# A change to a kernel

A Trainium2 kernel in raw Bass. Each change is traced through the code before it is run; then its result is given, and at the end why.

## The kernel

This version passes the check below. Lines that stand in the diff are not repeated here, as marked.

~~~python
import concourse.bass as bass
# ... lines 2 to 7 stand in the diff
ACT = mybir.ActivationFunctionType
AX = mybir.AxisListType
class Tile:
    def __init__(self, loop, ahead):
        self.loop, self.ahead = loop, ahead
    def __add__(self, n):
        return Tile(self.loop, self.ahead + n)
    def __sub__(self, n):
        return Tile(self.loop, self.ahead - n)
    def times(self, each, more=0):
        if isinstance(self.loop, int):
            return (self.loop + self.ahead) * each + more
        return self.loop * each + (self.ahead * each + more)
    def odd(self):
        return (self.loop + self.ahead) % 2
    def below(self, n):
        return isinstance(self.loop, int) and self.loop + self.ahead < n
def afm_tower(nc, gnn, ids, tables, w1, b1, w2, b2, w3, attn_w, attn_b, out):
    P = 128
    B, D = gnn.shape
    F = len(tables)
    T = B // P
    K = (F - 1) // 2
    FX = F + K
    PAIRS = K * F
    HALF = PAIRS // 2
    GROUPS = 4
# ... lines 35 to 58 stand in the diff
            return ctx.enter_context(nc.sbuf_tensor(name, shape, dt))
        def pb(name, shape):
            return ctx.enter_context(nc.psum_tensor(name, shape, FP32))
        def sem(name):
            return ctx.enter_context(nc.semaphore(name))
        ids_all = sb("ids_all", [P, T, F], I32)
        ids_now = sb("ids_now", [P, F], I32)
        ids_seen = sb("ids_seen", [P, 1], I32)
# ... lines 67 to 92 stand in the diff
        neg_max = sb("neg_max", [P, 1])
# ... lines 94 to 111 stand in the diff
        s_zero = sem("dve_zeros_made")
        s_setup_t = sem("setup_transposed")
# ... lines 114 to 119 stand in the diff
        s_max = sem("max_ready")
        s_exp = sem("exp_ready")
        s_inv = sem("softmax_chain")
        s_attn = sem("attn_rows_ready")
        s_filled = {k: sem(f"{k}_filled") for k in ("attn_t", "fields", "mlp", "x_t")}
        s_emptied = {k: sem(f"{k}_emptied") for k in ("attn_t", "fields", "mlp", "x_t")}
        s_weighted = sem("weighted_ready")
# ... lines 127 to 133 stand in the diff
            with eng.Fori(0, T - 2) as loop:
                body(Tile(loop, 1), True, True)
            body(Tile(0, T - 1), True, False)
        @block.sync
        def _(sp):
            sp.dma_start(ids_all[:], ids.rearrange("(t p) f -> p t f", p=P)).then_inc(s_ids, 16)
            sp.dma_start(attn_w_rows, attn_w).then_inc(s_small, 16)
            sp.dma_start(gnn_rows, gnn.rearrange("(t p) a -> p t a", p=P)).then_inc(s_small, 16)
            sp.dma_start(attn_b_sb[:], attn_b.rearrange("(a n) -> a n", n=1), allow_slow_non_contiguous=True).then_inc(s_small, 16)
            sp.dma_start(w1_sb[:], w1.rearrange("(k p) n -> p k n", p=P)).then_inc(s_weights, 16)
            sp.dma_start(w2_sb[:], w2.rearrange("(k p) n -> p k n", p=P)).then_inc(s_weights, 16)
            sp.dma_start(w3_sb[:], w3.rearrange("(k p) n -> p (k n)", p=P), allow_slow_non_contiguous=True).then_inc(s_weights, 16)
            sp.dma_start(b1_sb[:], b1.rearrange("(m p) -> p m", p=P), allow_slow_non_contiguous=True).then_inc(s_weights, 16)
# ... lines 147 to 182 stand in the diff
                pool.wait_ge(s_ids_now, t.times(2, 1))
                nc.gpsimd.tensor_tensor(ids_seen[:], ids_now[:, 0:1], ids_now[:, 1:2], ALU.add).then_inc(s_ids_now, 1)
                for f in range(F):
                    nc.gpsimd.indirect_dma_start(
                        out=x_rows[:, f, :], out_offset=None, in_=tables[f],
                        in_offset=bass.IndirectOffsetOnAxis(ap=ids_now[:, f:f + 1], axis=0),
                    ).then_inc(s_gather, 16)
            pool.wait_ge(s_ids, 16)
            gather(Tile(0, 0), first=True)
            nc.gpsimd.memset(ident[:], 1.0).then_inc(s_const, 1)
            pool.wait_ge(s_const, 1)
            nc.gpsimd.affine_select(out=ident[:], in_=ident[:], compare_op=ALU.is_equal, fill=0.0, base=0,
                                    pattern=[[-1, P]], channel_multiplier=1).then_inc(s_const, 1)
            pool.wait_ge(s_const, 2)
            with pool.Fori(0, T - 1) as loop:
                gather(Tile(loop, 1))
        @block.scalar
        def _(act):
            def relus(t, s, j):
                act.wait_ge(s_hidden, t.times(P, s * GROUPS + j + 1))
# ... lines 203 to 210 stand in the diff
                nc.scalar.activation(dst, scores_v, ACT.Exp, bias=neg_max[:, 0:1],
# ... lines 212 to 252 stand in the diff
                part, sample, field = lo.ap
                lo = bass.AP(tensor=lo.tensor, offset=lo.offset, ap=[part, sample, [0, K], field])
                hi = x[:, :, 1:1 + F]
# ... lines 256 to 261 stand in the diff
                src = gnn_t[:, bass.ds(t.times(P), P)].rearrange("a (g s) -> a g s", g=GROUPS)
                nc.vector.tensor_scalar(dst, src, 1.0, None, ALU.mult).then_inc(s_blocks, 1)
            def row_max(t):
                dve.wait_ge(s_red, (t + 1).times(STEPS))
                nc.vector.tensor_reduce(neg_max[:, 0:1], scores_v, AX.XY, ALU.max, negate=True)\
                    .then_inc(s_max, 1)
            def attn(t):
                dve.wait_ge(s_exp, t.times(1, 1))
                nc.vector.reciprocal(inv_sum[:, 0:1], exp_sum[:, 0:1]).then_inc(s_inv, 1)
                dve.wait_ge(s_inv, t.times(2, 1))
                nc.vector.tensor_scalar(inv_par[:], parity[:], inv_sum[:, 0:1], None, ALU.mult)\
                    .then_inc(s_inv, 1)
                dve.wait_ge(s_inv, t.times(2, 2))
                for q in ODD:
                    first = attn_rows[:, q * FX + 1:q * FX + 2]
                    dst = bass.AP(tensor=first.tensor, offset=first.offset,
                                  ap=[first.ap[0], [1, K], [2 * FX + 1, F]])
# ... lines 279 to 370 stand in the diff
                    pe.wait_ge(s_exp, t.times(1))
                for h in range(2):
                    nc.tensor.matmul(scores[:, h, 0:HALF], zeros[:, 0:P], zeros[:], start=True, stop=False,
                                     skip_group_check=True)
            def reduce_step(t, s):
                if s == 0:
                    open_scores(t)
                    pe.wait_ge(s_blocks, t.times(1, 1))
                pe.wait_ge(s_fm, t.times(P, (s + 1) * GROUPS))
                for h in range(2):
                    for j in range(GROUPS):
                        at = j * PAIRS + h * HALF
                        last = nc.tensor.matmul(scores[32 * j:32 * j + 32, h, 0:HALF], gnn_blocks[:, j, s, :],
                                                fm[:, s % 2, at:at + HALF], start=False, stop=s == STEPS - 1,
# ... lines 385 to 483 stand in the diff
    from concourse import mybir as _mybir
    from concourse.bass_utils import run_bass_kernel_spmd as _run
    nc = _bacc.Bacc("TRN2", target_bir_lowering=False, num_devices=1)
    arrays = {}
    def given(name):
        a = _np.ascontiguousarray(inputs[name])
        arrays[f"in_{name}"] = a
        return nc.dram_tensor(f"in_{name}", a.shape, _mybir.dt.from_np(a.dtype), kind="ExternalInput").ap()
    fields = inputs["ids"].shape[1]
    args = [given("r_gnn_feature"), given("ids"), [given(f"tbl_{f}") for f in range(fields)]]
    args += [given(n) for n in ("W_top1", "b_top1", "W_top2", "b_top2", "W_top3", "L0_rec_attn_W", "L0_rec_attn_b")]
    out = nc.dram_tensor("out_y", (inputs["ids"].shape[0], 1), FP32, kind="ExternalOutput").ap()
    afm_tower(nc, *args, out)
    r = _run(nc, [arrays], core_ids=[0])
    return r.results[0]["out_y"]
~~~

## The check

Each version is built for the chip and then run in the instruction-level simulator with its race detector on. The run must end, and the outputs must be finite and agree with the reference within bounds. A version can fail by a data race, a semaphore race, a deadlock, NaN or inf, wrong values, a read of memory that it has not written, or a refusal by the build. The simulator fills memory that was never written with NaN and refuses most reads of bytes that still belong to an earlier tile.

## Change 1, to the kernel above

~~~diff
--- before.py
+++ after.py
@@ -2,6 +2,7 @@
 from concourse import mybir
 from contextlib import ExitStack
 FP32 = mybir.dt.float32
+FP32R = mybir.dt.float32r
 BF16 = mybir.dt.bfloat16
 I32 = mybir.dt.int32
 ALU = mybir.AluOpType
@@ -35,24 +36,32 @@
     STEPS = P // GROUPS
     H1, H2 = w1.shape[1], w2.shape[1]
     K1, M1, K2, M2 = w1.shape[0] // P, H1 // P, H2 and H1 // P, H2 // P
+    NATIVE = 1
+    SPLIT = GROUPS - NATIVE
     FB = 4
-    FCH = -(-F // FB)
-    YS = 8
+    FU = 2 * FB
+    FUNITS = -(-F // FU)
+    YB = 8
+    YS = 2 * YB
     YR = P // YS
+    FIELD_BUFS = 3
     ODD = range(2)
     jobs = {s: [] for s in range(STEPS)}
-    for c in range(FCH):
-        jobs[2 + c // 2].append(("attn_t", c))
-        jobs[STEPS - 3 - FCH + c].append(("x_t", c))
-    for r in range(YR):
-        jobs[7 + r // 2].append(("fields", r))
+    for c in range(FUNITS):
+        jobs[2 + c].append(("attn_t", c))
+        jobs[STEPS - 5 - FUNITS + c].append(("x_t", c))
+    for n in range(YR):
+        jobs[2 + FUNITS + n].append(("fields", n))
     for n in range(3):
-        jobs[15 + n + (n > 0)].append(("mlp", n))
-    bank_of, n = {}, 0
+        jobs[3 + FUNITS + YR + 2 * n].append(("mlp", n))
+    COUNT = {"attn_t": FUNITS, "fields": YR, "mlp": 3, "x_t": FUNITS}
+    RING = 3
+    units = []
     for s in range(STEPS):
-        for job in jobs[s]:
-            bank_of[job] = n % 2
-            n += 1
+        if s == STEPS - 1:
+            units += [None] * (-(len(units) + GROUPS) % RING)
+        units += [("sample", s * GROUPS + j) for j in range(GROUPS)] + jobs[s]
+    place = {u: n for n, u in enumerate(units) if u}
     ctx = ExitStack()
     with ctx:
         def sb(name, shape, dt=FP32):
@@ -67,26 +76,30 @@
         x_rows = sb("x_rows", [P, F, D])
         xt = sb("xt", [D, 2, P, FX])
         inner = sb("inner", [D, 2, GROUPS * PAIRS])
+        inner_hi = sb("inner_hi", [D, 2, SPLIT * PAIRS], FP32R)
+        inner_lo = sb("inner_lo", [D, 2, SPLIT * PAIRS], FP32R)
         fm = sb("fm", [P, 2, GROUPS * PAIRS])
         gnn_blocks = sb("gnn_blocks", [P, GROUPS, STEPS, STEPS])
-        x_fields = sb("x_fields", [P, P // 2, D])
+        x_fields = sb("x_fields", [P, FIELD_BUFS, YS // 2, D])
         attn_rows = sb("attn_rows", [P, F * 2 * FX])
         exp_rows = sb("exp_rows", [P, PAIRS])
         attn_t = sb("attn_t", [2 * FX, F, P])
-        weighted = sb("weighted", [D, 2, YS, F])
+        weighted = sb("weighted", [D, YS, F])
         w1_sb = sb("w1_sb", [P, K1, H1])
         w2_sb = sb("w2_sb", [P, K2, H2])
         w3_sb = sb("w3_sb", [P, M2])
         b1_sb = sb("b1_sb", [P, M1])
         b2_sb = sb("b2_sb", [P, M2])
         attn_wt = sb("attn_wt", [D, P])
+        attn_wt_hi = sb("attn_wt_hi", [D, P], FP32R)
+        attn_wt_lo = sb("attn_wt_lo", [D, P], FP32R)
         attn_b_sb = sb("attn_b_sb", [P, 1])
         gnn_t = sb("gnn_t", [P, B])
         pooled = sb("pooled", [D, P])
         pooled100 = sb("pooled100", [D, P])
         h1 = sb("h1", [P, M1, P])
         h2 = sb("h2", [P, M2, P])
-        y_row = sb("y_row", [1, B])
+        y_row = sb("y_row", [1, P])
         ident = sb("ident", [P, P])
         zeros = sb("zeros", [P, HALF], BF16)
         parity = sb("parity", [P, 2])
@@ -94,18 +107,19 @@
         exp_sum = sb("exp_sum", [P, 1])
         inv_sum = sb("inv_sum", [P, 1])
         inv_par = sb("inv_par", [P, 2])
-        gnn_rows = x_fields[:, 0:T, :]
-        attn_w_rows = x_fields[:, T, :]
-        hidden = [pb(f"hidden{i}", [P, 2, 512]) for i in range(2)]
+        gnn_rows = x_fields[:, 0, 0:T, :]
+        attn_w_rows = x_fields[:, 1, 0, :]
+        ring = [pb(f"ring{i}", [P, 2, 512]) for i in range(RING)]
         scores = pb("scores", [P, 2, 512])
-        side = [pb(f"side{i}", [P, 512]) for i in range(2)]
+        def banks(unit):
+            return ring[place[unit] % RING]
         scores_v = scores[:, :, 0:HALF]
         table_rows = nc.dram_tensor("x_dram", (B, F, D), FP32, kind="Internal").ap()
         s_ids = sem("ids_loaded")
         s_ids_now = sem("ids_now_copied")
         s_gather = sem("rows_gathered")
         s_store = sem("rows_stored")
-        s_fields = sem("fields_loaded")
+        s_fields = [sem(f"fields_loaded{i}") for i in range(FIELD_BUFS)]
         s_small = sem("small_inputs_loaded")
         s_weights = sem("mlp_weights_loaded")
         s_const = sem("constants_made")
@@ -114,6 +128,8 @@
         s_setup = sem("setup_copied")
         s_blocks = sem("gnn_blocks_written")
         s_inner = sem("inner_ready")
+        s_hi = sem("inner_hi_ready")
+        s_lo = sem("inner_lo_ready")
         s_hidden = sem("hidden_ready")
         s_fm = sem("fm_ready")
         s_red = sem("step_reduced")
@@ -127,7 +143,13 @@
         s_pooled = sem("pooled_summed")
         s_pooled100 = sem("pooled_scaled")
         s_out = sem("out_stored")
-        COUNT = {"attn_t": FCH, "fields": YR, "mlp": 3, "x_t": FCH}
+        def taken_out(t, unit):
+            kind, n = unit
+            if kind == "sample":
+                return s_fm, t.times(P, n + 1)
+            if kind == "fields":
+                return s_weighted, t.times(YR, n + 1)
+            return s_emptied[kind], t.times(COUNT[kind], n + 1)
         block = ctx.enter_context(nc.Block())
         def tiles(eng, body):
             body(Tile(0, 0), False, True)
@@ -147,36 +169,42 @@
             sp.dma_start(b2_sb[:], b2.rearrange("(m p) -> p m", p=P), allow_slow_non_contiguous=True).then_inc(s_weights, 16)
             def store_rows(t):
                 sp.wait_ge(s_gather, t.times(16 * F, 16 * F))
-                sp.wait_ge(s_small, 48)
                 sp.dma_start(table_rows[bass.ds(t.times(P), P), :, :], x_rows[:]).then_inc(s_store, 16)
-            def load_fields(t, first=False):
-                sp.wait_ge(s_store, t.times(16, 16))
-                if first:
-                    sp.wait_ge(s_setup, 3)
-                else:
-                    sp.wait_ge(s_filled["mlp"], t.times(3, -2))
-                rows = table_rows[bass.ds(t.times(P), P), :, :].rearrange("(s q) f d -> q f s d", q=2)
+            def load_fields(t, r):
+                rows = table_rows[bass.ds(t.times(P, r * YS), YS), :, :].rearrange("(s q) f d -> q f s d", q=2)
+                to = x_fields[:, r % FIELD_BUFS, :, :]
                 for q in ODD:
-                    sp.dma_start(x_fields[q * FX:q * FX + F], rows[q]).then_inc(s_fields, 16)
-                    sp.dma_start(x_fields[q * FX + F:(q + 1) * FX], rows[q, 0:K]).then_inc(s_fields, 16)
+                    sp.dma_start(to[q * FX:q * FX + F], rows[q]).then_inc(s_fields[r % FIELD_BUFS], 16)
+                    sp.dma_start(to[q * FX + F:(q + 1) * FX], rows[q, 0:K]).then_inc(s_fields[r % FIELD_BUFS], 16)
+            def after(t, store):
+                for r in range(YR):
+                    if r == 0:
+                        sp.wait_ge(s_store, t.times(16, 16))
+                    if r < FIELD_BUFS and not t.below(1):
+                        last = [n for n in range(YR) if n % FIELD_BUFS == r][-1]
+                        sp.wait_ge(s_filled["fields"], t.times(YR, last + 1 - YR))
+                    if r >= FIELD_BUFS:
+                        sp.wait_ge(s_filled["fields"], t.times(YR, r - FIELD_BUFS + 1))
+                    load_fields(t, r)
+                if store:
+                    store_rows(t + 2)
             store_rows(Tile(0, 0))
-            load_fields(Tile(0, 0), first=True)
             store_rows(Tile(0, 1))
-            with sp.Fori(0, T - 2) as loop:
-                load_fields(Tile(loop, 1))
-                store_rows(Tile(loop, 2))
-            load_fields(Tile(0, T - 1))
-            sp.wait_ge(s_emptied["mlp"], 3 * T)
-            sp.dma_start(out.rearrange("b n -> n b"), y_row[:]).then_inc(s_out, 16)
+            sp.wait_ge(s_setup, 3)
+            after(Tile(0, 0), True)
+            with sp.Fori(0, T - 3) as loop:
+                after(Tile(loop, 1), True)
+            after(Tile(0, T - 2), False)
+            after(Tile(0, T - 1), False)
             sp.wait_ge(s_store, 16 * T)
-            sp.wait_ge(s_out, 16)
+            sp.wait_ge(s_out, 16 * T)
         @block.gpsimd
         def _(pool):
             def gather(t, first=False):
                 if not first:
                     pool.wait_ge(s_ids_now, t.times(2))
                     pool.wait_ge(s_gather, t.times(16 * F))
-                    pool.wait_ge(s_filled["x_t"], t.times(FCH))
+                    pool.wait_ge(s_filled["x_t"], t.times(FUNITS))
                     pool.wait_ge(s_store, t.times(16))
                 nc.gpsimd.tensor_copy(ids_now[:], ids_all[:, bass.ds(t.times(1), 1), :].rearrange("p t f -> p (t f)"))\
                     .then_inc(s_ids_now, 1)
@@ -203,8 +231,13 @@
                 if j == 0 and not (s < 2 and t.below(1)):
                     act.wait_ge(s_red, t.times(STEPS, s - 1))
                 dst = fm[:, s % 2, j * PAIRS:(j + 1) * PAIRS].rearrange("p (h n) -> p h n", h=2)
-                nc.scalar.activation(dst, hidden[j % 2][:, :, 0:HALF], ACT.Relu,
+                nc.scalar.activation(dst, banks(("sample", s * GROUPS + j))[:, :, 0:HALF], ACT.Relu,
                                      bias=attn_b_sb[:, 0:1]).then_inc(s_fm, 1)
+            def round_inner(t, s):
+                act.wait_ge(s_inner, t.times(STEPS, s + 1))
+                if not (t.below(1) and s < 2):
+                    act.wait_ge(s_hidden, t.times(P, (s - 1) * GROUPS))
+                nc.scalar.copy(inner_hi[:, s % 2, :], inner[:, s % 2, NATIVE * PAIRS:]).then_inc(s_hi, 1)
             def exps(t):
                 act.wait_ge(s_max, t.times(1, 1))
                 dst = exp_rows[:].rearrange("p (h n) -> p h n", h=2)
@@ -212,41 +245,68 @@
                                      accum_out=exp_sum[:, 0:1]).then_inc(s_exp, 1)
             def evacuate(t, job):
                 kind, c = job
+                src = banks(job)
+                act.wait_ge(s_filled[kind], t.times(COUNT[kind], c + 1))
+                if kind in ("attn_t", "x_t"):
+                    n = min(FU, F - FU * c)
+                    h = -(-n // FB)
+                    src = src[:, 0:h, 0:min(n, FB) * P].rearrange("p h (f b) -> p (h f) b", b=P)
                 if kind == "attn_t":
-                    n = min(FB, F - FB * c)
-                    act.wait_ge(s_filled[kind], t.times(FCH, c + 1))
-                    nc.scalar.copy(attn_t[:, FB * c:FB * c + n, :],
-                                   side[bank_of[job]][0:2 * FX, 0:n * P].rearrange("p (f b) -> p f b", b=P))\
-                        .then_inc(s_emptied[kind], 1)
+                    last = nc.scalar.copy(attn_t[:, FU * c:FU * c + n, :], src[0:2 * FX])
+                if kind == "x_t":
+                    for at in (0, F)[:1 + (FU * c < K)]:
+                        dst = xt[:, bass.ds(t.odd(), 1), :, at + FU * c:at + FU * c + n]\
+                            .rearrange("d o b f -> d f (o b)")
+                        last = nc.scalar.copy(dst, src)
                 if kind == "mlp" and c < 2:
                     m, b, h = ((M1, b1_sb, h1), (M2, b2_sb, h2))[c]
-                    act.wait_ge(s_filled[kind], t.times(3, c + 1))
                     for i in range(m):
-                        last = nc.scalar.activation(h[:, i, :], side[bank_of[job]][:, i * P:(i + 1) * P],
+                        last = nc.scalar.activation(h[:, i, :], src[:, 0, i * P:(i + 1) * P],
                                                     ACT.Relu, bias=b[:, i:i + 1])
-                    last.then_inc(s_emptied[kind], 1)
+                if kind == "mlp" and c == 2:
+                    if not t.below(1):
+                        act.wait_ge(s_out, t.times(16))
+                    last = nc.scalar.copy(y_row[:], src[0:1, 0, 0:P])
+                last.then_inc(s_emptied[kind], 1)
+                if kind == "mlp" and c == 2:
+                    act.wait_ge(s_emptied[kind], t.times(3, 3))
+                    act.dma_start(out[bass.ds(t.times(P), P), :].rearrange("b n -> n b"), y_row[:]).then_inc(s_out, 16)
             def tile(t, before, behind):
                 for s in range(STEPS):
                     relus(t, s, 0)
                     if before and s == 1:
                         exps(t - 1)
-                    if before and s > 0:
-                        for job in jobs[s - 1]:
-                            evacuate(t - 1, job)
                     for j in range(1, GROUPS):
                         relus(t, s, j)
+                    if s < STEPS - 2:
+                        round_inner(t, s + 2)
+                    elif behind:
+                        round_inner(t + 1, s + 2 - STEPS)
+                    for job in jobs[s]:
+                        if job[0] == "x_t" and behind:
+                            evacuate(t + 1, job)
+                        if job[0] in ("attn_t", "mlp") and before:
+                            evacuate(t - 1, job)
             act.wait_ge(s_small, 48)
             act.wait_ge(s_weights, 80)
+            act.wait_ge(s_setup, 3)
+            nc.scalar.copy(attn_wt_hi[:], attn_wt[:]).then_inc(s_setup, 1)
+            for c in range(FUNITS):
+                evacuate(Tile(0, 0), ("x_t", c))
+            for s in range(2):
+                round_inner(Tile(0, 0), s)
             tiles(act, tile)
             exps(Tile(0, T - 1))
             for s in range(STEPS):
                 for job in jobs[s]:
-                    evacuate(Tile(0, T - 1), job)
+                    if job[0] in ("attn_t", "mlp"):
+                        evacuate(Tile(0, T - 1), job)
         @block.vector
         def _(dve):
             def product(t, s):
                 if not (t.below(1) and s < 2):
-                    dve.wait_ge(s_hidden, t.times(P, (s - 1) * GROUPS))
+                    dve.wait_ge(s_hidden, t.times(P, (s - 2) * GROUPS + NATIVE))
+                    dve.wait_ge(s_lo, t.times(STEPS, s - 1))
                 x = xt[:, bass.ds(t.odd(), 1), s:(GROUPS - 1) * STEPS + s + 1:STEPS, :]\
                     .rearrange("d o g f -> d (o g) f")
                 lo = x[:, :, 0:F]
@@ -256,6 +316,10 @@
                 hi = bass.AP(tensor=hi.tensor, offset=hi.offset, ap=[part, sample, [1, K], field])
                 dst = inner[:, s % 2, :].rearrange("d (g k f) -> d g k f", g=GROUPS, k=K)
                 nc.vector.tensor_tensor(dst, lo, hi, ALU.mult).then_inc(s_inner, 1)
+            def rest_of_inner(t, s):
+                dve.wait_ge(s_hi, t.times(STEPS, s + 1))
+                nc.vector.tensor_tensor(inner_lo[:, s % 2, :], inner[:, s % 2, NATIVE * PAIRS:],
+                                        inner_hi[:, s % 2, :].bitcast(FP32), ALU.subtract).then_inc(s_lo, 1)
             def gnn_block(t):
                 b = gnn_blocks[:].rearrange("a g s c -> a g (s c)")
                 dst = b[:, :, 0:(STEPS - 1) * (STEPS + 1) + 1:STEPS + 1]
@@ -279,92 +343,99 @@
                     last = nc.vector.tensor_scalar(dst, exp_rows[:].rearrange("p (k i) -> p k i", k=K),
                                                    inv_par[:, q:q + 1], None, ALU.mult)
                 last.then_inc(s_attn, 1)
-            def evacuate_x(t, c):
-                n = min(FB, F - FB * c)
-                dve.wait_ge(s_filled["x_t"], t.times(FCH, c + 1))
-                src = side[bank_of[("x_t", c)]][:, 0:n * P].rearrange("d (f b) -> d f b", b=P)
-                for at in (0, F)[:1 + (FB * c < K)]:
-                    dst = xt[:, bass.ds(t.odd(), 1), :, at + FB * c:at + FB * c + n]\
-                        .rearrange("d o b f -> d f (o b)")
-                    last = nc.vector.tensor_scalar(dst, src, 1.0, None, ALU.mult)
-                last.then_inc(s_emptied["x_t"], 1)
             def weigh(t, r):
-                w = weighted[:, r % 2, :, :]
                 dve.wait_ge(s_filled["fields"], t.times(YR, r + 1))
-                x = xt[:, bass.ds(t.odd(), 1), YS * r:YS * r + YS, 0:F].rearrange("d o b f -> d (o b) f")
-                y = side[bank_of[("fields", r)]][:, 0:YS * F].rearrange("d (b f) -> d b f", f=F)
+                x = xt[:, bass.ds(t.odd(), 1), YS * r:YS * r + YS, 0:F].rearrange("d o (h b) f -> d (o h) b f", h=2)
+                y = banks(("fields", r))[:, :, 0:YB * F].rearrange("d h (b f) -> d h b f", f=F)
+                w = weighted[:].rearrange("d (h b) f -> d h b f", h=2)
                 nc.vector.tensor_tensor(w, y, x, ALU.mult).then_inc(s_weighted, 1)
-                if r > 0:
-                    dve.wait_ge(s_pooled, t.times(YR, r))
                 dve.wait_ge(s_weighted, t.times(YR, r + 1))
-                nc.vector.tensor_reduce(pooled[:, YS * r:YS * r + YS], w, AX.X, ALU.add)\
+                nc.vector.tensor_reduce(pooled[:, YS * r:YS * r + YS], weighted[:], AX.X, ALU.add)\
                     .then_inc(s_pooled, 1)
+                dve.wait_ge(s_pooled, t.times(YR, r + 1))
                 if r == YR - 1:
-                    dve.wait_ge(s_pooled, t.times(YR, YR))
                     nc.vector.tensor_scalar(pooled100[:], pooled[:], 100.0, None, ALU.mult)\
                         .then_inc(s_pooled100, 1)
-            def evacuate(t, job):
-                kind, c = job
-                if kind == "fields":
-                    weigh(t, c)
-                if kind == "mlp" and c == 2:
-                    dve.wait_ge(s_filled[kind], t.times(3, 3))
-                    nc.vector.tensor_scalar(y_row[0:1, bass.ds(t.times(P), P)], side[bank_of[job]][0:1, 0:P],
-                                            1.0, None, ALU.mult).then_inc(s_emptied[kind], 1)
             def tile(t, before, behind):
                 for s in range(STEPS):
-                    if before and s == 0:
-                        row_max(t - 1)
-                        gnn_block(t)
+                    if s < STEPS - 1:
+                        rest_of_inner(t, s + 1)
+                    elif behind:
+                        rest_of_inner(t + 1, 0)
                     if s < STEPS - 2:
                         product(t, s + 2)
                     elif behind:
                         if s == STEPS - 2:
-                            dve.wait_ge(s_emptied["x_t"], (t + 2).times(FCH))
+                            dve.wait_ge(s_emptied["x_t"], (t + 2).times(FUNITS))
                         product(t + 1, s + 2 - STEPS)
+                    if before and s == 0:
+                        row_max(t - 1)
+                        gnn_block(t)
                     if before and s == 1:
                         attn(t - 1)
                     for job in jobs[s]:
-                        if job[0] == "x_t" and behind:
-                            evacuate_x(t + 1, job[1])
-                        if job[0] != "x_t" and before:
-                            evacuate(t - 1, job)
+                        if job[0] == "fields" and before:
+                            weigh(t - 1, job[1])
             nc.vector.memset(gnn_blocks[:], 0.0).then_inc(s_zero, 1)
             nc.vector.memset(attn_rows[:], 0.0).then_inc(s_zero, 1)
             nc.vector.memset(zeros[:], 0.0).then_inc(s_zero, 1)
             dve.wait_ge(s_const, 2)
             nc.vector.tensor_reduce(parity[:], ident[:].rearrange("p (n q) -> p q n", q=2), AX.X, ALU.add)\
                 .then_inc(s_zero, 1)
-            for n in range(2):
-                dve.wait_ge(s_setup_t, n + 1)
-                nc.vector.tensor_copy(gnn_t[:, n * 4 * P:(n + 1) * 4 * P], side[n][:]).then_inc(s_setup, 1)
-            dve.wait_ge(s_setup_t, 3)
-            nc.vector.tensor_copy(attn_wt[:], side[0][:, 0:P]).then_inc(s_setup, 1)
+            dve.wait_ge(s_setup_t, 1)
+            nc.vector.tensor_copy(gnn_t[:].rearrange("a (h b) -> a h b", h=2), ring[0][:]).then_inc(s_setup, 1)
+            dve.wait_ge(s_setup_t, 2)
+            nc.vector.tensor_copy(attn_wt[:], ring[1][:, 0, 0:P]).then_inc(s_setup, 2)
+            dve.wait_ge(s_setup, 4)
+            nc.vector.tensor_tensor(attn_wt_lo[:], attn_wt[:], attn_wt_hi[:].bitcast(FP32), ALU.subtract)\
+                .then_inc(s_setup, 1)
             dve.wait_ge(s_zero, 4)
-            dve.wait_ge(s_setup, 2)
             gnn_block(Tile(0, 0))
-            for c in range(FCH):
-                evacuate_x(Tile(0, 0), c)
-            dve.wait_ge(s_emptied["x_t"], FCH)
+            dve.wait_ge(s_emptied["x_t"], FUNITS)
             product(Tile(0, 0), 0)
             product(Tile(0, 0), 1)
+            rest_of_inner(Tile(0, 0), 0)
             tiles(dve, tile)
             row_max(Tile(0, T - 1))
             attn(Tile(0, T - 1))
             for s in range(STEPS):
                 for job in jobs[s]:
-                    evacuate(Tile(0, T - 1), job)
+                    if job[0] == "fields":
+                        weigh(Tile(0, T - 1), job[1])
         @block.tensor
         def _(pe):
-            def hidden_of(t, s):
+            def claim(t, unit, before, behind):
+                n = place[unit] - RING
+                while n >= 0:
+                    old = units[n]
+                    there = old and (old[0] == "sample" or (behind if old[0] == "x_t" else before))
+                    if there:
+                        of = t if old[0] == "sample" else t + 1 if old[0] == "x_t" else t - 1
+                        pe.wait_ge(*taken_out(of, old))
+                        return
+                    n -= RING
+                if not t.below(1):
+                    assert units[n][0] == "sample"
+                    pe.wait_ge(*taken_out(t - 1, units[n]))
+            def hidden_of(t, s, before, behind):
                 pe.wait_ge(s_inner, t.times(STEPS, s + 1))
                 for j in range(GROUPS):
-                    if not (t.below(1) and s == 0 and j < 2):
-                        pe.wait_ge(s_fm, t.times(P, s * GROUPS + j - 1))
+                    unit = ("sample", s * GROUPS + j)
+                    claim(t, unit, before, behind)
+                    if j == NATIVE:
+                        pe.wait_ge(s_lo, t.times(STEPS, s + 1))
                     for h in range(2):
-                        at = j * PAIRS + h * HALF
-                        last = nc.tensor.matmul(hidden[j % 2][:, h, 0:HALF], attn_wt[:],
-                                                inner[:, s % 2, at:at + HALF], start=True, stop=True)
+                        dst = banks(unit)[:, h, 0:HALF]
+                        if j < NATIVE:
+                            at = j * PAIRS + h * HALF
+                            last = nc.tensor.matmul(dst, attn_wt[:], inner[:, s % 2, at:at + HALF],
+                                                    start=True, stop=True)
+                            continue
+                        at = (j - NATIVE) * PAIRS + h * HALF
+                        hi, lo = inner_hi[:, s % 2, at:at + HALF], inner_lo[:, s % 2, at:at + HALF]
+                        nc.tensor.matmul(dst, attn_wt_lo[:], hi, start=True, stop=False)
+                        nc.tensor.matmul(dst, attn_wt_hi[:], lo, start=False, stop=False)
+                        last = nc.tensor.matmul(dst, attn_wt_hi[:], hi, start=False, stop=True)
                     last.then_inc(s_hidden, 1)
             def open_scores(t):
                 if not t.below(1):
@@ -385,99 +456,86 @@
                                                 skip_group_check=True)
                 last.then_inc(s_red, 1)
             def transpose_x(t, c):
-                bank = side[bank_of[("x_t", c)]]
                 if c == 0:
                     pe.wait_ge(s_gather, t.times(16 * F, 16 * F))
-                    if not t.below(2):
-                        pe.wait_ge(s_emptied["mlp"], (t - 1).times(3))
-                if c >= 2:
-                    pe.wait_ge(s_emptied["x_t"], t.times(FCH, c - 1))
-                for n in range(min(FB, F - FB * c)):
-                    last = nc.tensor.transpose(bank[:, n * P:(n + 1) * P], x_rows[:, FB * c + n, :], ident[:])
+                for n in range(min(FU, F - FU * c)):
+                    last = nc.tensor.transpose(banks(("x_t", c))[:, n // FB, n % FB * P:(n % FB + 1) * P],
+                                               x_rows[:, FU * c + n, :], ident[:])
                 last.then_inc(s_filled["x_t"], 1)
-            def work(t, job, last_tile=False):
+            def work(t, job):
                 kind, c = job
-                bank = side[bank_of[job]]
+                bank = banks(job)
                 if kind == "attn_t":
                     if c == 0:
                         pe.wait_ge(s_attn, t.times(1, 1))
-                        if last_tile:
-                            pe.wait_ge(s_emptied["mlp"], t.times(3))
-                        else:
-                            pe.wait_ge(s_emptied["x_t"], (t + 2).times(FCH))
-                    if c >= 2:
-                        pe.wait_ge(s_emptied[kind], t.times(FCH, c - 1))
                     cols = attn_rows[:].rearrange("p (i c) -> p i c", i=F)
-                    for n in range(min(FB, F - FB * c)):
-                        last = nc.tensor.transpose(bank[0:2 * FX, n * P:(n + 1) * P], cols[:, FB * c + n, :],
-                                                   ident[:])
-                    last.then_inc(s_filled[kind], 1)
+                    for n in range(min(FU, F - FU * c)):
+                        last = nc.tensor.transpose(bank[0:2 * FX, n // FB, n % FB * P:(n % FB + 1) * P],
+                                                   cols[:, FU * c + n, :], ident[:])
                 if kind == "fields":
-                    if c < 2:
-                        pe.wait_ge(s_emptied["attn_t"], (t + 1).times(FCH))
-                    else:
-                        pe.wait_ge(s_weighted, t.times(YR, c - 1))
                     if c == 0:
-                        pe.wait_ge(s_fields, (t + 1).times(64))
+                        pe.wait_ge(s_emptied["attn_t"], t.times(FUNITS, FUNITS))
+                    buf, loads = c % FIELD_BUFS, len(range(c % FIELD_BUFS, YR, FIELD_BUFS))
+                    pe.wait_ge(s_fields[buf], t.times(loads * 64, (c // FIELD_BUFS + 1) * 64))
                     for n in range(YS // 2):
                         pair = c * (YS // 2) + n
                         rhs = attn_t[:, :, 2 * pair:2 * pair + 2].rearrange("p i b -> p b i")
-                        last = nc.tensor.matmul(bank[:, n * 2 * F:(n + 1) * 2 * F], x_fields[0:2 * FX, pair, :],
-                                                rhs, start=True, stop=True)
-                    last.then_inc(s_filled[kind], 1)
-                if kind == "mlp" and c == 0:
-                    pe.wait_ge(s_weighted, (t + 1).times(YR))
-                    pe.wait_ge(s_pooled100, t.times(1, 1))
+                        h, at = divmod(n, YB // 2)
+                        last = nc.tensor.matmul(bank[:, h, at * 2 * F:(at + 1) * 2 * F],
+                                                x_fields[0:2 * FX, c % FIELD_BUFS, n, :], rhs, start=True, stop=True)
+                if kind == "mlp":
                     g = gnn_t[:, bass.ds(t.times(P), P)]
-                    for m in range(M1):
-                        for k, z in enumerate((g, pooled100[:], g)):
-                            last = nc.tensor.matmul(bank[:, m * P:(m + 1) * P], w1_sb[:, k, m * P:(m + 1) * P], z,
-                                                    start=k == 0, stop=k == K1 - 1)
-                    last.then_inc(s_filled[kind], 1)
-                if kind == "mlp" and c == 1:
-                    pe.wait_ge(s_emptied[kind], t.times(3, 1))
-                    for m in range(M2):
-                        for k in range(K2):
-                            last = nc.tensor.matmul(bank[:, m * P:(m + 1) * P], w2_sb[:, k, m * P:(m + 1) * P],
-                                                    h1[:, k, :], start=k == 0, stop=k == K2 - 1)
-                    last.then_inc(s_filled[kind], 1)
-                if kind == "mlp" and c == 2:
-                    pe.wait_ge(s_emptied[kind], t.times(3, 2))
-                    for k in range(M2):
-                        last = nc.tensor.matmul(bank[0:1, 0:P], w3_sb[:, k:k + 1], h2[:, k, :],
-                                                start=k == 0, stop=k == M2 - 1)
-                    last.then_inc(s_filled[kind], 1)
+                    w, ins, m_of = ((w1_sb, (g, pooled100[:], g), M1),
+                                    (w2_sb, [h1[:, k, :] for k in range(K2)], M2),
+                                    (w3_sb, [h2[:, k, :] for k in range(M2)], 1))[c]
+                    if c == 0:
+                        pe.wait_ge(s_pooled100, t.times(1, 1))
+                    else:
+                        pe.wait_ge(s_emptied[kind], t.times(3, c))
+                    for m in range(m_of):
+                        for k, z in enumerate(ins):
+                            cols = w[:, k, m * P:(m + 1) * P] if c < 2 else w[:, k:k + 1]
+                            dst = bank[:, 0, m * P:(m + 1) * P] if c < 2 else bank[0:1, 0, 0:P]
+                            last = nc.tensor.matmul(dst, cols, z, start=k == 0, stop=k == len(ins) - 1)
+                last.then_inc(s_filled[kind], 1)
             def tile(t, before, behind):
                 for s in range(STEPS):
-                    hidden_of(t, s)
+                    hidden_of(t, s, before, behind)
                     if s > 0:
                         reduce_step(t, s - 1)
                     elif before:
                         reduce_step(t - 1, STEPS - 1)
                     for job in jobs[s]:
                         if job[0] == "x_t" and behind:
+                            claim(t, job, before, behind)
                             transpose_x(t + 1, job[1])
                         if job[0] != "x_t" and before:
+                            claim(t, job, before, behind)
                             work(t - 1, job)
             pe.wait_ge(s_const, 2)
             pe.wait_ge(s_small, 48)
-            for n in range(2):
-                for i in range(4):
-                    last = nc.tensor.transpose(side[n][:, i * P:(i + 1) * P], gnn_rows[:, n * 4 + i, :], ident[:])
-                last.then_inc(s_setup_t, 1)
-            pe.wait_ge(s_setup, 1)
-            nc.tensor.transpose(side[0][:, 0:P], attn_w_rows, ident[:]).then_inc(s_setup_t, 1)
-            pe.wait_ge(s_setup, 3)
+            for i in range(T):
+                last = nc.tensor.transpose(ring[0][:, i // 4, i % 4 * P:(i % 4 + 1) * P], gnn_rows[:, i, :], ident[:])
+            last.then_inc(s_setup_t, 1)
+            nc.tensor.transpose(ring[1][:, 0, 0:P], attn_w_rows, ident[:]).then_inc(s_setup_t, 1)
+            pe.wait_ge(s_setup, 5)
             pe.wait_ge(s_weights, 80)
-            for c in range(FCH):
+            for c in range(FUNITS):
+                if c >= RING:
+                    pe.wait_ge(s_emptied["x_t"], c - RING + 1)
                 transpose_x(Tile(0, 0), c)
+            pe.wait_ge(s_emptied["x_t"], FUNITS)
             pe.wait_ge(s_zero, 4)
             tiles(pe, tile)
             reduce_step(Tile(0, T - 1), STEPS - 1)
-            for s in range(STEPS):
-                for job in jobs[s]:
-                    if job[0] != "x_t":
-                        work(Tile(0, T - 1), job, last_tile=True)
+            tail = [job for s in range(STEPS) for job in jobs[s] if job[0] != "x_t"]
+            for n, job in enumerate(tail):
+                same = [old for old in tail[:n] if place[old] % RING == place[job] % RING]
+                if same:
+                    pe.wait_ge(*taken_out(Tile(0, T - 1), same[-1]))
+                else:
+                    pe.wait_ge(s_fm, T * P)
+                work(Tile(0, T - 1), job)
 def kernel(**inputs):
     import numpy as _np
     import concourse.bacc as _bacc
~~~

### Trace

**Step 1. The hunks in order.**
- Constants: FP32R; units of FU=8 fields; YS=16, YR=8; FIELD_BUFS=3; `jobs` replaced; `units`/`place` map samples and jobs onto RING=3.
- Buffers: `inner_hi`, `inner_lo`, `attn_wt_hi`, `attn_wt_lo` new; `x_fields`, `y_row` shrink; `weighted` is single. PSUM: `ring` replaces `hidden` and `side`.
- Semaphores: `s_fields` becomes a list; `s_hi`, `s_lo` new; `taken_out`.
- SP: field loads are split into eight, with stores two tiles ahead. Pool: the count is FUNITS.
- ACT: `round_inner`, x_t evacuation, output DMA. DVE: `rest_of_inner`, 16-sample `weigh`.
- PE: `claim`, split matmuls, new setup and tail.

**Step 2. Sizes.** F is not printed. `zeros[:, 0:P]` needs HALF>=128, `2 * FX` rows need to fit 128, and PAIRS must be even. With F odd, as K=(F-1)/2 pairings need, and K a multiple of 4, as the earlier x_t copy at F + 4c needs, F is 25, 33 or 41; 41 overfills SBUF in the earlier code. The x_t copy at F + 8c for `FU * c < K` needs K to be a multiple of 8: F=33 gives K=16 and writes 33..48, exactly FX=49. F=25 (K=12) would run to 41 past FX=37. The unit size of 8 and the trimmed buffers point to F=33, which is a presumption.

**Step 3. Space at F=33.** PSUM is 3*2+2 = 8 banks. In SBUF, with H1=512 and H2=256 and D=128, the old bytes were: ids 1192, x_rows 16896, xt 50176, inner and fm 33792, gnn_blocks 16384, x_fields 32768, attn_rows 12936, exp_rows 2112, attn_t 16896, weighted 2112, weights 10240, attn_wt 512, gnn_t 4096, pooled pair 1024, h1 and h2 3072, y_row 4096, ident 512, zeros 528, and about 60 of scalars: 209404. The change is -20480 (x_fields) +25344 (hi, lo) +1024 (attn_wt pair) -3584 (y_row), giving 211708. Against about 208 KiB it fits, narrowly, on assumed layer widths.

**Step 4. Ring arithmetic.** FUNITS=5: attn_t at steps 2..6, fields 7..14, mlp 16, 18, 20, x_t 22..26. Units before step 31 number 124+21=145; one None is added; the total is 150, a multiple of 3. For n<0, `units[n]` is one of samples 125..127, in the same slot as n mod 3. Absent jobs are skipped to an older unit. The slot's previous holder is always the one waited for.

**Step 5. Prologue.** `s_setup`: gnn_t +1, attn_wt +2 = 3; ACT waits 3 and adds 1; DVE waits 4 and adds 1; PE waits 5. Could the increment of 2 be refused? The Trainium skill's overview says compute semaphores step by 1, which leaves a small doubt; nothing printed shows a refusal. x_t 0..4 lie five units apart, so slots rotate with period 3, and `s_emptied["x_t"], c - RING + 1` guards c=3 and 4. PE then waits for all five before samples, which closes the unclaimed first samples of tile 0.

**Step 6. inner, hi, lo.** `product(s)` overwrites `inner[s%2]`. Its readers at s-2 are the native matmul, `round_inner` and `rest_of_inner`. It waits `s_hidden` (s-2)*4+1 and `s_lo` s-1, and that lo itself followed hi. For s=2 these are 1 and 1. `round_inner(s)` waits `s_hidden` (s-1)*4, which is all of step s-2; at s=0 of the next tile it is 128(t+1)-4, step 30. `rest_of_inner` inherits that through `s_hi`. PE at j=1 waits `s_lo` s+1. All four buffers are guarded, and both matmul operands are FP32R, written as FP32R by ACT and DVE. The three products accumulate in one bank per h with start only on the first.

**Step 7. Does the pipeline lock?** Step 0 of tile t: DVE does rest(1) (hi from ACT's step 31), product(2) (needs only hidden j=0), then row_max, which waits for PE's reduce of t-1 after hidden_of(0). ACT's round_inner(2) needs product(2), already before row_max. At step 1 exps needs row_max; PE's open_scores needs exps, which needs only relu(1,0). PE step 2 needs lo 3, at the top of DVE step 1, with hi 3 from ACT step 0. At step 6, ACT evacuates attn_t after round_inner(8), whose product DVE makes in step 6. Each dependency points backwards, so there is no cycle.

**Step 8. Field loads.** Per load 4*16=64. Buffer counts are 3, 3, 2, matching `loads`. r=0,1,2 wait for the previous tile's units 6, 7, 5; r>=3 waits for r-3. Initial contents of buffers 0 and 1 are released by `s_setup` 3, after the setup transposes, which had waited `s_small` 48; so the removed SP wait is covered. after(0) blocks until PE tile 1 and then stores tile 2; x_t(2) needs only gather(2), which needs store(1), done before after(0). The loop runs t=1..5, storing 3..7, and after(6), after(7) store none: eight stores. No cycle arises.

**Step 9. xt and fields.** ACT writes `xt[(t+1).odd]` at steps 22..26 while weigh(t-1) read that half at 7..14. PE's mlp 0 at step 16 waits `s_pooled100`, and the x_t transposes follow on PE, whose matmuls complete in order, so ACT's wait on filled x_t carries the order. Product(t+1,0) waits (t+2)*5 evacuations. `weighted` single: the `s_pooled` r+1 wait precedes the next write. A fields bank uses 4*66=264 columns of 512 per half, and weigh takes only one PSUM input.

**Step 10. Output and tail.** `y_row` waits `s_out` 16t before rewriting, and the DMA waits `s_emptied` 3t+3; SP ends on 16*T. The tail waits for all samples or for the last holder of the slot. For c=4, n=1, h=1: source [P,1,128], destination one field. h1 and h2 waits are as counts 3t+1 and 3t+2 demand.

**Step 11. Weighing.** No race, cycle or unwritten read was found. The riskiest access is the rewriting of `inner_lo` under the split matmuls, closed by `act.wait_ge(s_hidden, t.times(P, (s - 1) * GROUPS))` through `s_hi`. Remaining doubts are the build: narrow SBUF, presumed F, and the increment of 2. The forecast is a pass.

Verdict before the run: it passes the check (chance of passing: 80 in 100).

### Result

The version passed the check.

## Why change 1 passed

A near version failed with a semaphore race:

~~~text
SemaphoreRace: PE (I-5195) waits for semaphore $104 fields_loaded >= 64, which can be met by SP (I-67) (incremented it to 16), SP (I-68) (incremented it to 32), SP (I-69) (incremented it to 48), SP (I-70) (incremented it to 64) and also by SP (I-75) (incremented it to 144), SP (I-76) (incremented it to 160), SP (I-77) (incremented it to 176), SP (I-78) (incremented it to 192): on hardware the wait may pass after either.
~~~

From that version to this one:

~~~diff
--- before.py
+++ after.py
@@ -120,5 +120,5 @@
         s_gather = sem("rows_gathered")
         s_store = sem("rows_stored")
-        s_fields = sem("fields_loaded")
+        s_fields = [sem(f"fields_loaded{i}") for i in range(FIELD_BUFS)]
         s_small = sem("small_inputs_loaded")
         s_weights = sem("mlp_weights_loaded")
@@ -173,8 +173,8 @@
             def load_fields(t, r):
                 rows = table_rows[bass.ds(t.times(P, r * YS), YS), :, :].rearrange("(s q) f d -> q f s d", q=2)
-                to = x_fields[:, (r + YR * 0) % FIELD_BUFS, :, :]
+                to = x_fields[:, r % FIELD_BUFS, :, :]
                 for q in ODD:
-                    sp.dma_start(to[q * FX:q * FX + F], rows[q]).then_inc(s_fields, 16)
-                    sp.dma_start(to[q * FX + F:(q + 1) * FX], rows[q, 0:K]).then_inc(s_fields, 16)
+                    sp.dma_start(to[q * FX:q * FX + F], rows[q]).then_inc(s_fields[r % FIELD_BUFS], 16)
+                    sp.dma_start(to[q * FX + F:(q + 1) * FX], rows[q, 0:K]).then_inc(s_fields[r % FIELD_BUFS], 16)
             def after(t, store):
                 for r in range(YR):
@@ -476,5 +476,6 @@
                     if c == 0:
                         pe.wait_ge(s_emptied["attn_t"], t.times(FUNITS, FUNITS))
-                    pe.wait_ge(s_fields, t.times(YR * 64, (c + 1) * 64))
+                    buf, loads = c % FIELD_BUFS, len(range(c % FIELD_BUFS, YR, FIELD_BUFS))
+                    pe.wait_ge(s_fields[buf], t.times(loads * 64, (c // FIELD_BUFS + 1) * 64))
                     for n in range(YS // 2):
                         pair = c * (YS // 2) + n
~~~

The easiest place to break is the field prefetch. For the first tile, where `not t.below(1)` is false, `after` issues r=0, 1 and 2 with no wait on PE between them, so twelve DMAs can be in flight together.

In the near version all twelve raised one `fields_loaded`. PE's wait for 64 was meant for I-67 to I-70, but I-75 to I-78, which reach 144 to 192 and by count are r=2, could supply increments towards it. The message shows the fault: increments that the wait did not count, ordered neither after the wait nor after the increments it counted, could help to meet it. The DMA page says the same of the chip: DMAs finish independently, and each in-flight slot needs its own semaphore.

Here `s_fields[r % FIELD_BUFS]` gives each buffer its own count. Within a buffer, loads cannot overlap. Load 3 waits on `s_filled["fields"]` for unit 0, and PE issued unit 0 only after `s_fields[0]` reached 64. The next tile's r=0 waits for unit 6, whose PE wait was 192 in tile 0. The four DMAs of one load share a semaphore safely, because PE waits for all 4*16=64. `loads` is 3, 3 and 2, so the per-tile bases are 192, 192 and 128.

The older kernel used one semaphore, but it loaded a whole tile, waited for all 64, and reloaded only after use.

The trace in hindsight. The forecast was right. Step 8 came nearest: it counted 64 per load, matched 3, 3 and 2 to `loads`, and found the reuse wait on r-3. It did not ask whether loads to different buffers could meet one wait, which is what the split semaphore prevents; step 11 named `inner_lo` as the riskiest access instead. Steps 2 and 3 rest on a presumed F=33 and assumed layer widths; the sum of 211708 bytes recounts on those. The pass settles that the build found space and accepted the `s_setup` increment of 2.

To carry over. When one bulk load is split into several prefetched loads that are waited for one by one, check that a semaphore's next load can be issued only after the wait for its previous load has passed or after that load's increments have all arrived; otherwise give each buffer its own semaphore.
